# A change to a kernel

A Trainium2 kernel in raw Bass. Each change is traced through the code before it is run; then its result is given, and at the end why.

## The inputs

From the reference program:

~~~python
kernel_name = 'mk_perceiver_d1_seqx_r8_52d259'
~~~

The reference program's inputs, by name, type and shape:

~~~text
x: float32 [16, 32, 128]
ctx_1024: float32 [16, 512, 128]
mask_BxS2_bf1: bool [16, 512]
L0_xattn_ln1_s: float32 [128]
L0_xattn_ln1_b: float32 [128]
L0_xattn_lnc_s: float32 [128]
L0_xattn_lnc_b: float32 [128]
L0_xattn_Wq: float32 [128, 1024]
L0_xattn_Wkv: float32 [128, 2048]
L0_xattn_null_kv: float32 [2, 64]
L0_xattn_Wo: float32 [1024, 128]
L0_xattn_lno_s: float32 [128]
L0_xattn_lno_b: float32 [128]
L0_attn_w_qkv: float32 [128, 384]
L0_attn_b_qkv: float32 [384]
L0_attn_w_out: float32 [128, 128]
L0_attn_b_out: float32 [128]
L0_ffn_gate_w: float32 [128, 8]
L0_ffn_dense_1_w: float32 [8, 512, 128]
L0_ffn_dense_1_b: float32 [8, 512]
L0_ffn_dense_2_w: float32 [8, 128, 256]
L0_ffn_dense_2_b: float32 [8, 128]
~~~

## The kernel

This version passes the check below. Parts that the changes do not touch are left out, as marked.

~~~python
from contextlib import ExitStack
import concourse.bass as bass
from concourse import mybir
ALU = mybir.AluOpType
ACT = mybir.ActivationFunctionType
AX = mybir.AxisListType
F32 = mybir.dt.float32
I32 = mybir.dt.int32
BF16 = mybir.dt.bfloat16
U8 = mybir.dt.uint8
P = 128
B, N, C = 16, 32, 128
M = 512
H, D = 16, 64
GB = P // N
G = B // GB
T = M // P
HG = H // GB
KC = H * D // P
LD = C // 16
LR = 32 // LD
LJ = N + 1
PADS = 64 - N
E = 8
EB = 4
BODY_STEPS = 54
POOL_STEPS = 33
SCALE = H ** -0.5
BIG = 3e38
MAGIC = 0x5F3759DF
V_LN1S, V_LN1B, V_LNCS, V_LNCB, V_BQ, V_BK, V_BV, V_NK, V_NV = range(9)
V_B1 = 9
V_N = V_B1 + E * 4
K_ID, K_R, K_V, K_IOTA = 0, P, P + LR, 2 * P + LR
K_COLS = K_IOTA + E
def at(t, i):
    return t[i] if isinstance(i, int) else t[bass.ds(i, 1)].squeeze(0)
def col(t, i):
    return t[:, i] if isinstance(i, int) else t[:, bass.ds(i, 1)].squeeze(1)
class Chain:
    def __init__(self, eng, sem):
        self.eng, self.sem, self.n, self.base = eng, sem, 0, 0
    def link(self, ins):
        ins.then_inc(self.sem, 1)
        self.n += 1
        self.eng.wait_ge(self.sem, self.base + self.n)
    def loop(self, it, per_body):
        self.start = self.n
        self.base = it * per_body
        self.per_body = per_body
    def end(self, times):
        assert self.n - self.start == self.per_body, (self.n - self.start, self.per_body)
        self.n += (times - 1) * self.per_body
        self.base = 0
def inv_sqrt(eng, link, tmp, out, var, eps, n, stt):
    v, a = (t[:, 0:n] for t in tmp)
    link(eng.tensor_scalar(v, var, eps, None, ALU.add))
    link(eng.tensor_scalar(out.bitcast(I32), v.bitcast(I32), -0.5, float(MAGIC), ALU.mult, ALU.add))
    for _ in range(3):
        link(eng.tensor_tensor(a, out, out, ALU.mult))
        if stt:
            link(eng.scalar_tensor_tensor(a, a, -0.5, v, ALU.mult, ALU.mult))
            link(eng.scalar_tensor_tensor(out, a, 1.5, out, ALU.add, ALU.mult))
        else:
            link(eng.tensor_tensor(a, a, v, ALU.mult))
            link(eng.tensor_scalar(a, a, -0.5, 1.5, ALU.mult, ALU.add))
            link(eng.tensor_tensor(out, out, a, ALU.mult))
def perceiver(nc, x, ctx_in, mask, vec, rows, const, wqT, wkT, wvT, wv, wo, wqkv, wout, gate, w1, w2, b2, out):
    with ExitStack() as ctx:
        def sb(name, shape, dt=F32):
            return ctx.enter_context(nc.sbuf_tensor(name, shape, dt))
        def ps(name, shape=(P, 512)):
            return ctx.enter_context(nc.psum_tensor(name, list(shape), F32))
        def sem(name):
            return ctx.enter_context(nc.semaphore(name))
        X = sb("X", [P, G, C])
        VEC = sb("VEC", [P, V_N])
        ROWS = sb("ROWS", [P, 3, C])
        CON = sb("CON", [P, K_COLS])
        WqT = sb("WqT", [P, KC, C])
        WkT = sb("WkT", [P, KC, C])
        WvT = sb("WvT", [P, KC, C])
        Wv = sb("Wv", [P, H * D])
        Wo = sb("Wo", [P, KC, C])
# ... lines 85 to 88 left out
        CTX = sb("CTX", [P, B, T, C])
        MK8 = sb("MK8", [P, B, M], U8)
        MB = sb("MB", [P, 2, M], BF16)
        A = sb("A", [P, H, C])
        Bm = sb("Bm", [P, H, C])
        U = sb("U", [P, P])
        NVW = sb("NVW", [P, C])
        NKblk = sb("NKblk", [P, KC * P])
        NVblk = sb("NVblk", [P, KC * P])
        nvk = sb("nvk", [P, KC])
        xnT = sb("xnT", [P, G * P])
        sn_pad = sb("sn_pad", [P, G * P])
        SNR = sb("SNR", [P, B, N])
        rowtmp = sb("rowtmp", [P, G, C])
        NC = sb("NC", [P, GB, T, C])
        cnT = sb("cnT", [P, 2, M])
        QK = sb("QK", [P, GB, H, N])
        SM = sb("SM", [P, GB, HG, M])
        PT = sb("PT", [P, T, M])
        AC = sb("AC", [P, H, P])
        PNR = sb("PNR", [P, GB, N])
        PNT = sb("PNT", [P, P])
        OUT1 = sb("OUT1", [P, C])
        cstat = sb("cstat", [P, GB * T, 6])
        cmv = sb("cmv", [P, GB * T, 2])
        crs = sb("crs", [P, GB * T])
        cnm = sb("cnm", [P, GB * T])
# ... lines 116 to 126 left out
        nt_v = sb("nt_v", [P, GB * T])
        nt_a = sb("nt_a", [P, GB * T])
# ... lines 129 to 136 left out
        XR = sb("XR", [P, GB, LR, N])
# ... lines 138 to 142 left out
        SL = sb("SL", [P, 16, LJ])
        PL = sb("PL", [P, 16, N])
        PLT = sb("PLT", [P, 4, P])
# ... lines 146 to 168 left out
        pS = [ps("pS0"), ps("pS1")]
        pP = [ps("pP0"), ps("pP1")]
        pA, pC = ps("pA"), ps("pC")
        pM = [ps("pM0"), ps("pM1")]
        ld_x, ld_vec, ld_con, ld_rows = sem("ld_x"), sem("ld_vec"), sem("ld_con"), sem("ld_rows")
        ld_wq, ld_wk, ld_wvT, ld_wv, ld_wo = sem("ld_wq"), sem("ld_wk"), sem("ld_wvT"), sem("ld_wv"), sem("ld_wo")
        ld_ctx = [sem(f"ld_ctx{g}") for g in range(G)]
# ... lines 176 to 179 left out
        moments_ready = sem("moments_ready")
        out_inv = sem("out_inv")
        inv_ready = sem("inv_ready")
# ... lines 183 to 187 left out
        x_normed, xT_ready, xT_copied = sem("x_normed"), sem("xT_ready"), sem("xT_copied")
        nk_placed, u_ready, u_copied = sem("nk_placed"), sem("u_ready"), sem("u_copied")
        vb_ready, nv_placed, nvw_ready, nvw_copied = sem("vb_ready"), sem("nv_placed"), sem("nvw_ready"), sem("nvw_copied")
        wA_ready, wA_copied = sem("wA_ready"), sem("wA_copied")
        wB_ready, wB_copied = sem("wB_ready"), sem("wB_copied")
        masked = sem("masked")
        sn_ready, sn_copied, sn_rows = sem("sn_ready"), sem("sn_copied"), sem("sn_rows")
        ctx_normed, cT_ready, cT_copied = sem("ctx_normed"), sem("cT_ready"), sem("cT_copied")
# ... lines 196 to 213 left out
        def passed(eng, i):
            if not isinstance(i, int):
                eng.sem_inc(wait_passed[eng.engine], 1)
# ... lines 217 to 219 left out
        def _(sp):
            sp.dma_start(X[:, :, :], x.rearrange("(g p) c -> p g c", p=P)).then_inc(ld_x, 16)
            sp.dma_start(VEC[:, :], vec).then_inc(ld_vec, 16)
            sp.dma_start(CON[:, :], const).then_inc(ld_con, 16)
            sp.dma_start(WqT[:, :, :], wqT.rearrange("(k p) c -> p k c", p=P)).then_inc(ld_wq, 16)
            sp.dma_start(WkT[:, :, :], wkT.rearrange("(k p) c -> p k c", p=P)).then_inc(ld_wk, 16)
            for g in range(G):
                sp.dma_start(CTX[:, GB * g:GB * (g + 1), :, :],
                             ctx_in[GB * g * M:GB * (g + 1) * M, :].rearrange("(b p t) c -> p b t c", p=P, t=T)
                             ).then_inc(ld_ctx[g], 16)
                if g == 0:
                    sp.dma_start(Wv[:, :], wv).then_inc(ld_wv, 16)
                    sp.dma_start(WvT[:, :, :], wvT.rearrange("(k p) c -> p k c", p=P)).then_inc(ld_wvT, 16)
                    sp.dma_start(Wo[:, :, :], wo.rearrange("(k p) c -> p k c", p=P)).then_inc(ld_wo, 16)
            sp.dma_start(ROWS[:, :, :], rows.broadcast_to([P, 3, C])).then_inc(ld_rows, 16)
            sp.dma_start(Wqkv[:, :], wqkv).then_inc(ld_loc, 16)
            sp.dma_start(Wout[:, :], wout).then_inc(ld_loc, 16)
            sp.dma_start(Gate[:, :], gate).then_inc(ld_loc, 16)
            sp.dma_start(B2[:, :], b2).then_inc(ld_loc, 16)
            for e in range(E):
                if e >= EB:
                    sp.wait_ge(e_y, e - EB + 1)
                sp.dma_start(W1s[e % EB][:, :, :, :], w1[e]).then_inc(ld_e[e % EB], 16)
                sp.dma_start(W2s[e % EB][:, :, :], w2[e]).then_inc(ld_e[e % EB], 16)
            sp.wait_ge(e_yc, E + 1)
            sp.dma_start(out.rearrange("(g p) c -> p g c", p=P), X[:, :, :]).then_inc(st_out, 16)
            sp.wait_ge(st_out, 16)
        @block.gpsimd
        def _(pool):
            pool.memset(NKblk[:, :], 0.0).then_inc(blk_zero, 1)
            pool.memset(NVblk[:, :], 0.0).then_inc(blk_zero, 1)
            pool.memset(PNR[:, :, :], 0.0).then_inc(blk_zero, 1)
            def mask_bias(b, k):
                pool.tensor_copy(MB[:, k, :], col(MK8, b)).then_inc(mask_copied, 1)
                pool.wait_ge(mask_copied, b + 1)
                passed(pool, b)
                pool.tensor_scalar(MB[:, k, :], MB[:, k, :], BIG, -BIG, ALU.mult, ALU.add).then_inc(mask_ready, 1)
            ch = Chain(pool, pool_step)
            def link(ins):
                ch.link(ins)
                passed(pool, ch.base)
            def ctx_inv(k, pairs):
                c = slice(k * T, (k + 2) * T)
                pool.wait_ge(moments_ready, pairs)
                passed(pool, pairs)
                inv_sqrt(pool, link, (cn_v, cn_a), crs[:, c], cmv[:, c, 1], 1e-6, 2 * T, False)
                link(pool.tensor_tensor(cnm[:, c], cmv[:, c, 0], crs[:, c], ALU.mult))
                pool.tensor_scalar(cnm[:, c], cnm[:, c], -1.0, None, ALU.mult).then_inc(inv_ready, 1)
            def out_norm(g):
                xr = col(X, g)
                pool.wait_ge(out_inv, g + 1)
                passed(pool, g)
                link(pool.tensor_scalar(y1[:, :], OUT1[:, :], omv[:, 0:1], ors[:, :], ALU.subtract, ALU.mult))
                link(pool.tensor_tensor(y1[:, :], y1[:, :], ROWS[:, 0, :], ALU.mult))
                link(pool.tensor_tensor(y1[:, :], y1[:, :], ROWS[:, 1, :], ALU.add))
                pool.tensor_tensor(xr, xr, y1[:, :], ALU.add).then_inc(x1_ready, 1)
            pool.wait_ge(ld_mask, 16)
            mask_bias(0, 0)
            mask_bias(1, 1)
            ctx_inv(0, 1)
            ctx_inv(2, 2)
            def masks(b):
                for k in range(2):
                    pool.wait_ge(masked, (b + k - 1) * HG)
                    mask_bias(b + k, k)
            def body(it, first=False):
                masks(it * GB + 2)
                ctx_inv(0, it * 2 + 3)
                if not first:
                    out_norm(it - 1)
                masks(it * GB + 4)
                ctx_inv(2, it * 2 + 4)
            body(0, first=True)
            pool.wait_ge(ld_rows, 16)
            with pool.Fori(1, G - 1) as it:
                ch.loop(it - 1, POOL_STEPS)
                body(it)
            ch.end(G - 2)
            masks((G - 1) * GB + 2)
            out_norm(G - 2)
            out_norm(G - 1)
        @block.scalar
        def _(act):
            act.dma_start(MK8[:, :, :].rearrange("p b m -> p (b m)"), mask.broadcast_to([P, B * M])).then_inc(ld_mask, 16)
            def copy_cT(b, k, first=False):
                act.wait_ge(cT_ready, b + 1)
                if not first:
                    act.wait_ge(scores_ready, b * HG - HG)
                act.activation(cnT[:, k % 2, :], pC[:, :], ACT.Identity, bias=VEC[:, V_LNCB:V_LNCB + 1],
                               scale=VEC[:, V_LNCS:V_LNCS + 1]).then_inc(cT_copied, 1)
            def copy_qk(g, first=False):
                for q in range(HG):
                    act.wait_ge(qk_ready, g * HG + q + 1)
                    if q == 0 and not first:
                        act.wait_ge(scores_ready, g * GB * HG)
                    act.copy(QK[:, :, GB * q:GB * (q + 1), :].rearrange("p k h i -> p h k i"),
                             pM[q % 2][:, :].rearrange("p (h k i) -> p h k i", h=GB, k=GB)).then_inc(qk_copied, 1)
            def exps(b, k, quartets=range(HG)):
                if 0 in quartets:
                    act.wait_ge(shift_ready, b + 1)
                    act.activation(pn[:, k, :], snm[:, k, :], ACT.Exp).then_inc(exp_done, 1)
                for q in quartets:
                    act.activation(SM[:, k, q, :], SM[:, k, q, :], ACT.Exp, bias=negm[:, k, q:q + 1],
                                   scale=SCALE, accum_out=rsum[:, k, q:q + 1]).then_inc(exp_done, 1)
            def copy_pT(b, tiles, first=False):
                for t in tiles:
                    act.wait_ge(probsT_ready, b * T + t + 1)
                    if t == 0 and not first:
                        act.wait_ge(pv_ready, b)
                    act.copy(PT[:, t, :], pP[t % 2][:, :]).then_inc(pt_copied, 1)
            def ctx_apply(g, k):
                if k % 2 == 0:
                    act.wait_ge(inv_ready, g * 2 + k // 2 + 1)
                for t in range(T):
                    n = k * T + t
                    ins = act.activation(NC[:, k, t, :], col(CTX, g * GB + k)[:, t, :],
                                         ACT.Identity, bias=cnm[:, n:n + 1], scale=crs[:, n:n + 1])
                ins.then_inc(ctx_normed, 1)
            def copy_ac(b, k, reads=None):
                act.wait_ge(pv_ready, b + 1)
                if reads is not None:
                    act.wait_ge(out_ready, reads)
                act.activation(AC[:, :, N * k:N * k + N], pA[:, :].rearrange("p (h i) -> p h i", h=H), ACT.Identity,
                               bias=VEC[:, V_LNCB:V_LNCB + 1], scale=VEC[:, V_LNCS:V_LNCS + 1]).then_inc(ac_copied, 1)
            def copy_out(g):
                act.wait_ge(out_ready, g + 1)
                act.copy(OUT1[:, :], pC[:, 0:C]).then_inc(out_copied, 1)
            def copy_xgT(g):
                act.wait_ge(l_xT, g + 1)
                act.copy(xgT[:, :], pC[:, 0:P])
                act.copy(XR[:, :, :, :], pC[:, 0:P].rearrange("p (b i) -> p b i", b=GB).unsqueeze(2)
                         .broadcast_to([P, GB, LR, N])).then_inc(l_xTc, 1)
            def local_qk(g):
                act.wait_ge(l_k, g + 1)
                act.activation(qT[:, :], pM[0][:, 0:P], ACT.Identity, bias=qbias[:, :], scale=LD ** -0.5)
                for r in range(LR):
                    ins = act.activation(Kbd[:, :, r, 0:N], pM[0][:, P:2 * P].rearrange("p (b i) -> p b i", b=GB),
                                         ACT.Identity, bias=kbias[:, r:r + 1], scale=CON[:, K_R + r:K_R + r + 1])
                ins.then_inc(l_kc, 1)
            def local_exp(g):
                act.wait_ge(l_sub, g + 1)
                act.activation(SL[:, :, :], SL[:, :, :], ACT.Exp).then_inc(l_exp, 1)
            def copy_plT(g):
                act.wait_ge(l_pT, g + 1)
                act.copy(PLT[:, :, :].rearrange("p a b -> p (a b)"), pM[0][:, :]).then_inc(l_pTc, 1)
            def copy_heads(W, q, done):
                for e in range(2):
                    ins = act.copy(W[:, 4 * q + e:4 * q + 4:2, :],
                                   (pP, pS)[q % 2][e][:, 0:2 * C].rearrange("p (a c) -> p a c", a=2))
                ins.then_inc(done, 1)
            act.wait_ge(u_ready, 1)
            act.copy(U[:, :], pC[:, 0:P]).then_inc(u_copied, 1)
            for q in range(H // 4):
                act.wait_ge(wA_ready, q + 1)
                copy_heads(A, q, wA_copied)
            act.wait_ge(sn_ready, 1)
            act.copy(sn_pad[:, :], pM[0][:, :]).then_inc(sn_copied, 1)
            copy_qk(0, True)
            for q in range(H // 4):
                act.wait_ge(wB_ready, q + 1)
                copy_heads(Bm, q, wB_copied)
            act.wait_ge(nvw_ready, 1)
            act.copy(NVW[:, :], pC[:, 0:C]).then_inc(nvw_copied, 1)
            act.wait_ge(ld_vec, 16)
            for k in range(GB - 1):
                ctx_apply(0, k)
            copy_cT(0, 0, True)
            copy_cT(1, 1, True)
            exps(0, 0)
            copy_cT(2, 2)
            def body(it, first=False, last=False):
                for k in range(GB):
                    b = it * GB + k
                    ahead = HG if k < 2 else 2
                    if not (first and k == 0):
                        copy_ac(b - 1, (k - 1) % GB, it if k == 1 and not first else None)
                    if k == 2 and not first:
                        copy_xgT(it - 1)
                    if not (last and k == GB - 1):
                        exps(b + 1, (k + 1) % GB, range(ahead))
                    if not (last and k > 0):
                        ctx_apply(it + (k + 3) // GB, (k + 3) % GB)
                    if k == 0 and not first:
                        copy_out(it - 1)
                    if k == 1 and not last:
                        copy_qk(it + 1)
                    copy_pT(b, (0, 1), first and k == 0)
                    if not (last and k == GB - 1):
                        exps(b + 1, (k + 1) % GB, range(ahead, HG))
                    if k == 2 and not first:
                        local_qk(it - 1)
                    if not (last and k > 0):
                        copy_cT(b + 3, k + 1)
                    copy_pT(b, (2,))
                    if k == 3 and not first:
                        copy_plT(it - 1)
                    copy_pT(b, (3,))
                    if k == 2 and not first:
                        local_exp(it - 1)
            act.wait_ge(pad_ready, 1)
            body(0, first=True)
            with act.Fori(1, G - 1) as it:
                body(it)
            body(G - 1, last=True)
            copy_ac(B - 1, GB - 1)
            for stage in (copy_out, copy_xgT, local_qk, local_exp, copy_plT):
                stage(G - 1)
            act.wait_ge(f_T, 1)
            act.copy(fnT[:, :], pC[:, :]).then_inc(f_Tc, 1)
            act.wait_ge(f_gd, 1)
            act.activation(gp2[:, :], gd[:, :], ACT.Exp).then_inc(f_ge, 1)
            act.wait_ge(f_wT, 1)
            act.copy(gwT[:, :], pP[1][0:E, :]).then_inc(f_wTc, 1)
            with act.Fori(0, E) as e:
                for i in range(2):
                    act.wait_ge(e_hc, e * 2 + i + 3)
                    act.activation(hs[:, i, :], hg[:, i, :], ACT.Gelu_apprx_sigmoid).then_inc(e_sg, 1)
        @block.tensor
        def _(pe):
            def head_products(L, R, q, done):
                for a in range(2):
                    for e in range(2):
                        ins = pe.matmul((pP, pS)[q % 2][e][:, a * C:(a + 1) * C], L[64 * e:64 * e + 64, 2 * q + a, :],
                                        R[64 * e:64 * e + 64, 2 * q + a, :], start=True, stop=True)
                ins.then_inc(done, 1)
            pe.wait_ge(ld_wq, 16)
            pe.wait_ge(nk_placed, 1)
            for c in range(KC):
                ins = pe.matmul(pC[:, 0:P], WqT[:, c, :], NKblk[:, c * P:(c + 1) * P], start=(c == 0), stop=(c == KC - 1))
            ins.then_inc(u_ready, 1)
            pe.wait_ge(ld_wk, 16)
            for q in range(H // 4):
                if q >= 2:
                    pe.wait_ge(wA_copied, q - 1)
                head_products(WqT, WkT, q, wA_ready)
            pe.wait_ge(x_normed, 1)
            pe.wait_ge(ld_con, 16)
            for g in range(G):
                ins = pe.transpose(pM[1][:, g * P:(g + 1) * P], rowtmp[:, g, :], ident)
            ins.then_inc(xT_ready, 1)
            pe.wait_ge(xT_copied, 1)
            pe.wait_ge(u_copied, 1)
            pe.matmul(pM[0][:, :], U[:, :], xnT[:, :], start=True, stop=True).then_inc(sn_ready, 1)
            def qk(g, first=False):
                for q in range(HG):
                    if not (first and q < 2):
                        pe.wait_ge(qk_copied, g * HG + q - 1)
                    for h in range(4):
                        ins = pe.matmul(pM[q % 2][:, h * P:(h + 1) * P], A[:, 4 * q + h, :],
                                        xnT[:, bass.ds(g * P, P)], start=True, stop=True)
                    ins.then_inc(qk_ready, 1)
            def ctx_T(b, k, first=False):
                pe.wait_ge(ctx_normed, b + 1)
                if not first:
                    pe.wait_ge(cT_copied, b)
                for t in range(T):
                    ins = pe.transpose(pC[:, t * P:(t + 1) * P], NC[:, k, t, :], ident)
                ins.then_inc(cT_ready, 1)
            def scores(b, k, g, first=False):
                pe.wait_ge(cT_copied, b + 1)
                if k == 0:
                    pe.wait_ge(qk_copied, g * HG + HG)
                for q in range(HG):
                    if not (first and q < 2):
                        pe.wait_ge(masked, b * HG + q - 1)
                    pe.matmul(pS[q % 2][:, :], QK[:, k, 4 * q:4 * q + 4, :].rearrange("p h i -> p (h i)"),
                              cnT[:, k % 2, :], start=True, stop=True).then_inc(scores_ready, 1)
            def probs_T(b, k, t, first=False):
                if t == 0:
                    pe.wait_ge(probs_normed, b * HG + HG)
                if not (first and t < 2):
                    pe.wait_ge(pt_copied, b * T + t - 1)
                for q in range(HG):
                    ins = pe.transpose(pP[t % 2][:, q * P:(q + 1) * P], SM[:, k, q, t * P:(t + 1) * P], ident)
                ins.then_inc(probsT_ready, 1)
            def pv(b, k, t, first=False):
                if t == 0 and not first:
                    pe.wait_ge(ac_copied, b)
                pe.wait_ge(pt_copied, b * T + t + 1)
                ins = pe.matmul(pA[:, :], NC[:, k, t, :], PT[:, t, :], start=(t == 0), stop=(t == T - 1))
                if t == T - 1:
                    ins.then_inc(pv_ready, 1)
            pe.wait_ge(ld_wv, 16)
            pe.wait_ge(ld_vec, 16)
            for c in range(KC):
                ins = pe.matmul(pA[:, c:c + 1], Wv[:, c * P:(c + 1) * P], VEC[:, V_LNCB:V_LNCB + 1], start=True, stop=True)
            ins.then_inc(vb_ready, 1)
            pe.wait_ge(sn_copied, 1)
            pe.wait_ge(wA_copied, H // 4)
            qk(0, True)
            pe.wait_ge(ld_wvT, 16)
            pe.wait_ge(ld_wo, 16)
            for q in range(H // 4):
                if q >= 2:
                    pe.wait_ge(wB_copied, q - 1)
                head_products(WvT, Wo, q, wB_ready)
            pe.wait_ge(nv_placed, 1)
            for c in range(KC):
                ins = pe.matmul(pC[:, 0:C], NVblk[:, c * P:(c + 1) * P], Wo[:, c, :], start=(c == 0), stop=(c == KC - 1))
            ins.then_inc(nvw_ready, 1)
            pe.wait_ge(nvw_copied, 1)
            pe.wait_ge(wB_copied, H // 4)
            ctx_T(0, 0, True)
            scores(0, 0, 0, True)
            ctx_T(1, 1)
            scores(1, 1, 0)
            ctx_T(2, 2)
            def project(g, contexts):
                pe.wait_ge(cT_copied, contexts)
                pe.wait_ge(pnT_ready, g + 1)
                pe.wait_ge(ac_copied, g * GB + GB)
                for h in range(H):
                    pe.matmul(pC[:, 0:C], AC[:, h, :], Bm[:, h, :], start=(h == 0), stop=False)
                pe.matmul(pC[:, 0:C], PNT[:, :], NVW[:, :], start=False, stop=True).then_inc(out_ready, 1)
            def local_T(g, contexts):
                pe.wait_ge(cT_copied, contexts)
                pe.wait_ge(l_xn, g + 1)
                pe.transpose(pC[:, 0:P], xg[:, :], ident).then_inc(l_xT, 1)
            def local_qkv(g):
                pe.wait_ge(l_xTc, g + 1)
                pe.matmul(pM[0][:, 0:P], Wqkv[:, 0:C], xgT[:, :], start=True, stop=True)
                pe.matmul(pM[0][:, P:2 * P], Wqkv[:, C:2 * C], xgT[:, :], start=True, stop=True).then_inc(l_k, 1)
                for b in range(GB):
                    ins = pe.matmul(pM[1][:, b * C:(b + 1) * C], XR[:, b, :, :].rearrange("p r i -> p (r i)"),
                                    Wqkv[:, 2 * C:3 * C], start=True, stop=True)
                ins.then_inc(l_v, 1)
            def local_scores(g):
# ... lines 547 to 549 left out
                for half in range(2):
                    for b in range(GB):
                        for bank in range(2):
                            r = 2 * bank + half
                            ins = pe.matmul(pM[bank][N * b:N * b + N, half * LR * LJ:(half + 1) * LR * LJ],
                                            qT[32 * r:32 * r + 32, N * b:N * b + N],
                                            Kbd[32 * r:32 * r + 32, b, :, :].rearrange("p r j -> p (r j)"),
# ... lines 557 to 561 left out
            def local_pT(g):
                pe.wait_ge(l_p, g + 1)
                for r in range(4):
                    ins = pe.transpose(pM[0][:, r * P:(r + 1) * P],
                                       PL[:, 4 * r:4 * r + 4, :].rearrange("p h j -> p (h j)"), ident)
                ins.then_inc(l_pT, 1)
            def local_pv(g):
                pe.wait_ge(l_pTc, g + 1)
                passed(pe, g)
                for b in range(GB):
                    for r in range(4):
                        ins = pe.matmul(pM[1][32 * r:32 * r + 32, N * b:N * b + N], Vbd[:, b, 32 * r:32 * r + 32],
                                        PLT[:, r, N * b:N * b + N], start=True, stop=True)
                ins.then_inc(l_o, 1)
            def local_out(g):
                pe.wait_ge(l_oc, g + 1)
                pe.matmul(pM[1][:, P:2 * P], oT[:, :], Wout[:, :], start=True, stop=True).then_inc(l_y, 1)
            def body(it, first=False, last=False):
                for k in range(GB):
                    b = it * GB + k
                    if not (last and k >= GB - 2):
                        scores(b + 2, (k + 2) % GB, it + (k + 2) // GB)
                    if k == 0 and not first:
                        project(it - 1, b + 3)
                    if k == 1 and not last:
                        qk(it + 1)
                    if k == 2 and not first:
                        local_qkv(it - 1)
                    probs_T(b, k, 0, first and k == 0)
                    probs_T(b, k, 1, first and k == 0)
                    if not (last and k > 0):
                        if k == 0 and not first:
                            pe.wait_ge(out_copied, it)
                        if k == 2 and not first:
                            pe.wait_ge(l_xTc, it)
                        ctx_T(b + 3, (k + 3) % GB)
                    probs_T(b, k, 2)
                    pv(b, k, 0, first and k == 0)
                    if k == 3 and not first:
                        local_pT(it - 1)
                    probs_T(b, k, 3)
                    pv(b, k, 1)
                    if k == 2 and not first:
                        local_scores(it - 1)
                    if k == 3 and not first:
                        local_pv(it - 1)
                    pv(b, k, 2)
                    if k == 3 and not first:
                        local_out(it - 1)
                    pv(b, k, 3)
                    if k == 1 and not first:
                        local_T(it - 1, B if last else b + 4)
# ... lines 614 to 639 left out
            def hidden(e, s, loads):
                pe.wait_ge(ld_e[s], loads)
                for i in range(2):
                    pe.wait_ge(e_hc, e * 2 + i + 1)
                    for v in range(2):
                        ins = pe.matmul((pS, pP)[i][v][:, :], W1s[s][:, v, i, :], fnT[:, :], start=True, stop=True)
                    ins.then_inc(e_h, 1)
            def down(e, s):
                pe.wait_ge(e_hT, e * 2 + 2)
                pe.wait_ge(e_yc, e + 1)
                for g in range(G):
                    for i in range(2):
                        ins = pe.matmul(pA[:, g * C:(g + 1) * C], hT[:, i, g * P:(g + 1) * P], W2s[s][:, i, :],
                                        start=(i == 0), stop=(i == 1))
                ins.then_inc(e_y, 1)
# ... lines 655 to 661 left out
        def _(dve):
            ch = Chain(dve, dve_step)
            link = ch.link
            def norm_rows(dst, src, eps, n):
# ... lines 666 to 672 left out
                link(ins)
                inv_sqrt(dve, link, (nt_v, nt_a), xrs[:, 0:n], xmv[:, 0:n, 1], eps, n, True)
                for g in range(n):
                    ins = dve.tensor_scalar(dst(g), src(g), xmv[:, g, 0:1], xrs[:, g:g + 1], ALU.subtract, ALU.mult)
                return ins
            def place(blk, src, done):
                for e in range(2):
                    for kp in range(2):
                        start = kp * 192 + 32 * e
                        ins = dve.tensor_copy(blk[64 * e:64 * e + 64, start:start + 3 * 257 + 1:257], src(e, kp))
                ins.then_inc(done, 1)
            dve.wait_ge(ld_vec, 16)
            dve.wait_ge(blk_zero, 3)
            place(NKblk, lambda e, kp: VEC[64 * e:64 * e + 64, V_NK:V_NK + 1].broadcast_to([64, 4]), nk_placed)
            dve.wait_ge(ld_x, 16)
            link(norm_rows(lambda g: rowtmp[:, g, :], lambda g: X[:, g, :], 1e-5, G))
            norm_rows(lambda g: rowtmp[:, g, :], lambda g: rowtmp[:, g, :], 1e-6, G).then_inc(x_normed, 1)
            def ctx_stats(g, k):
                passed(dve, g)
                for t in range(T):
                    src = CTX[:, GB * g + k, t, :] if isinstance(g, int) else col(CTX, g * GB + k)[:, t, :]
                    ins = dve.bn_stats(cstat[:, k * T + t, :], src)
                return ins
            def ctx_moments(g, k):
                ctx_stats(g, k)
                link(ctx_stats(g, k + 1))
                passed(dve, ch.base)
                for i in range(k * T, (k + 2) * T):
                    ins = dve.bn_aggr(cmv[:, i, :], cstat[:, i, :])
                ins.then_inc(moments_ready, 1)
            dve.wait_ge(xT_ready, 1)
            dve.tensor_scalar(xnT[:, :], pM[1][:, :], VEC[:, V_LN1S:V_LN1S + 1], VEC[:, V_LN1B:V_LN1B + 1],
                              ALU.mult, ALU.add).then_inc(xT_copied, 1)
            dve.wait_ge(vb_ready, 1)
            link(dve.tensor_scalar(nvk[:, :], pA[:, 0:KC], -1.0, VEC[:, V_NV:V_NV + 1], ALU.mult, ALU.add))
            place(NVblk, lambda e, kp: nvk[64 * e:64 * e + 64, kp:KC:2], nv_placed)
            dve.wait_ge(ld_ctx[0], 16)
            for k in range(0, GB, 2):
                ctx_moments(0, k)
            dve.wait_ge(sn_copied, 1)
            link(dve.transpose(SNR[:, :, :].rearrange("p b g -> p (b g)"), sn_pad[:, :]))
            def mask_max(b, k):
                dve.wait_ge(mask_ready, b + 1)
                for q in range(HG):
                    dve.wait_ge(scores_ready, b * HG + q + 1)
                    passed(dve, b)
                    ins = dve.tensor_tensor_reduce(SM[:, k, q, :], pS[q % 2][:, :], MB[:, k % 2, :], 1.0, -BIG,
                                                   ALU.add, ALU.max, mrow[:, k, q:q + 1])
                    ins.then_inc(masked, 1)
                dve.wait_ge(masked, b * HG + HG)
                null = col(SNR, b)[:, 0:HG]
                link(dve.tensor_tensor(mx4[:, :], mrow[:, k, :], null, ALU.max))
                link(dve.tensor_scalar(negm[:, k, :], mx4[:, :], -SCALE, None, ALU.mult))
                dve.scalar_tensor_tensor(snm[:, k, :], null, SCALE, negm[:, k, :], ALU.mult,
                                         ALU.add).then_inc(shift_ready, 1)
            def sums(b, k):
                dve.wait_ge(exp_done, (b + 1) * (HG + 1))
                link(dve.tensor_tensor(lsum[:, :], rsum[:, k, :], pn[:, k, :], ALU.add))
                link(dve.reciprocal(rinv[:, k, :], lsum[:, :]))
                for q in range(HG):
                    dve.tensor_scalar(SM[:, k, q, :], SM[:, k, q, :], rinv[:, k, q:q + 1], None,
                                      ALU.mult).then_inc(probs_normed, 1)
                link(dve.tensor_tensor(PNR[:, k, 0:HG], pn[:, k, :], rinv[:, k, :], ALU.mult))
            def local_norm1(g):
                dve.wait_ge(out_copied, g + 1)
                passed(dve, g)
                link(dve.bn_stats(ostat[:, :], OUT1[:, :]))
                passed(dve, g)
                link(dve.bn_aggr(omv[:, :], ostat[:, :]))
                inv_sqrt(dve, link, (nt_v, nt_a), ors[:, :], omv[:, 1:2], 1e-6, 1, True)
                dve.sem_inc(out_inv, 1)
            def local_norm2(g):
                xr = col(X, g)
                dve.wait_ge(x1_ready, g + 1)
                norm_rows(lambda _: xg[:, :], lambda _: xr, 1e-5, 1).then_inc(l_xn, 1)
            def local_v(g):
                dve.wait_ge(l_v, g + 1)
                dve.tensor_tensor(Vbd[:, :, :], pM[1][:, :].rearrange("p (b c) -> p b c", b=GB),
                                  CON[:, K_V:K_V + C].unsqueeze(1).broadcast_to([P, GB, C]), ALU.mult).then_inc(l_vc, 1)
            def local_max(g):
                dve.wait_ge(l_s1, g * 2 + 2)
                views = [pM[i][:, 0:2 * LR * LJ].rearrange("p (h j) -> p h j", j=LJ) for i in range(2)]
                for i in range(2):
                    ins = dve.tensor_reduce(lmax[:, 8 * i:8 * i + 8], views[i], AX.X, ALU.max)
                link(ins)
                for i in range(2):
                    ins = dve.tensor_tensor(SL[:, 8 * i:8 * i + 8, :], views[i],
                                            lmax[:, 8 * i:8 * i + 8].unsqueeze(2).broadcast_to([P, 8, LJ]),
                                            ALU.subtract)
                ins.then_inc(l_sub, 1)
            def local_probs(g):
                dve.wait_ge(l_exp, g + 1)
                link(dve.tensor_scalar(SL[:, :, N:LJ], SL[:, :, N:LJ], float(PADS), None, ALU.mult))
                link(dve.tensor_reduce(lden[:, :], SL[:, :, :], AX.X, ALU.add))
                link(dve.reciprocal(lrec[:, :], lden[:, :]))
                dve.tensor_tensor(PL[:, :, :], SL[:, :, 0:N], lrec[:, :].unsqueeze(2).broadcast_to([P, 16, N]),
                                  ALU.mult).then_inc(l_p, 1)
            def local_o(g):
                dve.wait_ge(l_o, g + 1)
                dve.tensor_scalar(oT[:, :], pM[1][:, 0:P], VEC[:, V_BV:V_BV + 1], None, ALU.add).then_inc(l_oc, 1)
            def local_add(g):
                xr = col(X, g)
                dve.wait_ge(l_y, g + 1)
                link(dve.tensor_tensor(xr, xr, pM[1][:, P:2 * P], ALU.add))
                link(dve.tensor_tensor(xr, xr, ROWS[:, 2, :], ALU.add))
            mask_max(0, 0)
            mask_max(1, 1)
            sums(0, 0)
            for g in range(1, G):
                dve.wait_ge(ld_ctx[g], 16)
            dve.wait_ge(ld_rows, 16)
            dve.tensor_scalar(qbias[:, :], VEC[:, V_BQ:V_BQ + 1], LD ** -0.5, None, ALU.mult)
            link(dve.tensor_scalar(kbias[:, :], CON[:, K_R:K_R + LR], VEC[:, V_BK:V_BK + 1], None, ALU.mult))
            for b in range(GB):
                ins = dve.tensor_copy(Kbd[:, b, :, N], kbias[:, :])
            ins.then_inc(pad_ready, 1)
            def body(it, first=False, last=False):
                for k in range(GB):
                    b = it * GB + k
                    if not (last and k >= GB - 2):
                        mask_max(b + 2, (k + 2) % GB)
                    if k == 2 and not first:
                        local_v(it - 1)
                    if k == 3 and not first:
                        local_probs(it - 1)
                    if k == GB - 1:
                        if not first:
                            dve.wait_ge(out_ready, it)
                        dve.transpose(PNT[:, :], PNR[:, :, :].rearrange("p k g -> p (k g)")).then_inc(pnT_ready, 1)
                        dve.wait_ge(pnT_ready, it + 1)
                    if not last and k == 0:
                        ctx_moments(it + 1, 0)
                    if not (last and k == GB - 1):
                        sums(b + 1, (k + 1) % GB)
                    if k == 1 and not first:
                        local_norm2(it - 1)
                    if not last and k == 1:
                        ctx_moments(it + 1, 2)
                    if k == 0 and not first:
                        local_norm1(it - 1)
                    if k == 2 and not first:
                        local_max(it - 1)
                    if k == 3 and not first:
                        local_o(it - 1)
                        local_add(it - 1)
            body(0, first=True)
            with dve.Fori(1, G - 1) as it:
                ch.loop(it - 1, BODY_STEPS)
                body(it)
            ch.end(G - 2)
            body(G - 1, last=True)
            for stage in (local_norm1, local_norm2, local_v, local_max, local_probs, local_o, local_add):
                stage(G - 1)
            norm_rows(lambda g: fn[:, g, :], lambda g: X[:, g, :], 1e-5, G).then_inc(f_n, 1)
            dve.tensor_scalar(b1v[:, :, :], VEC[:, V_B1:V_B1 + 4 * E].rearrange("p (e v i) -> p e v i", v=2, i=2)[:, :, 1, :],
                              1.0, None, ALU.add)
            dve.wait_ge(f_g, 1)
            link(dve.tensor_copy(gt[:, :, :].rearrange("p g e -> p (g e)"), pP[0][:, 0:G * E]))
            def bc(t):
                return t[:, :].unsqueeze(2).broadcast_to([P, G, E])
            def first_best(src, m, one_hot):
                link(dve.tensor_reduce(m[:, :], src[:, :, :], AX.X, ALU.max))
                link(dve.tensor_tensor(g_a[:, :, :], src[:, :, :], bc(m), ALU.is_equal))
                link(dve.tensor_tensor(g_a[:, :, :], g_a[:, :, :],
                                       CON[:, K_IOTA:K_IOTA + E].unsqueeze(1).broadcast_to([P, G, E]), ALU.mult))
                link(dve.tensor_reduce(gi[:, :], g_a[:, :, :], AX.X, ALU.max))
                link(dve.tensor_tensor(one_hot[:, :, :], g_a[:, :, :], bc(gi), ALU.is_equal))
            first_best(gt, gm1, g_is1)
            link(dve.scalar_tensor_tensor(g_rest[:, :, :], g_is1[:, :, :], -BIG, gt[:, :, :], ALU.mult, ALU.add))
            first_best(g_rest, gm2, g_is2)
            dve.tensor_tensor(gd[:, :], gm2[:, :], gm1[:, :], ALU.subtract).then_inc(f_gd, 1)
            dve.wait_ge(f_ge, 1)
            link(dve.tensor_scalar(gp1[:, :], gp2[:, :], 1.0, None, ALU.add))
            link(dve.reciprocal(gp1[:, :], gp1[:, :]))
            link(dve.tensor_tensor(gp2[:, :], gp2[:, :], gp1[:, :], ALU.mult))
            link(dve.tensor_tensor(g_is1[:, :, :], g_is1[:, :, :], bc(gp1), ALU.mult))
            link(dve.tensor_tensor(g_is2[:, :, :], g_is2[:, :, :], bc(gp2), ALU.mult))
            link(dve.tensor_tensor(gw[:, :, :], g_is1[:, :, :], g_is2[:, :, :], ALU.add))
            dve.sem_inc(f_w, 1)
            dve.wait_ge(f_b, 1)
            dve.tensor_tensor(X[:, :, :].rearrange("p g c -> p (g c)"), X[:, :, :].rearrange("p g c -> p (g c)"),
                              pA[:, :], ALU.add).then_inc(e_yc, 1)
            def clip(e):
                for i in range(2):
                    dve.wait_ge(e_h, e * 2 + i + 1)
                    bias = VEC[:, bass.ds(e * 4 + V_B1 + i, 1)]
                    dve.tensor_scalar(hg[:, i, :], (pS, pP)[i][0][:, :], bias, 9.0, ALU.add, ALU.min)
                    dve.tensor_scalar(hv[:, i, :], (pS, pP)[i][1][:, :], col(b1v, e)[:, i:i + 1], -8.0, ALU.add,
                                      ALU.max).then_inc(e_hc, 1)
            def swiglu(e, first=False):
                for i in range(2):
                    dve.wait_ge(e_sg, e * 2 + i + 1)
                    if i == 0 and not first:
                        dve.wait_ge(e_y, e)
                    dve.scalar_tensor_tensor(hT[:, i, :], hv[:, i, :], 10.0, hs[:, i, :], ALU.min,
                                             ALU.mult).then_inc(e_hT, 1)
            def add_expert(e):
                dve.wait_ge(e_y, e + 1)
                dve.wait_ge(e_yc, e + 1)
                for g in range(G):
                    ins = dve.scalar_tensor_tensor(X[:, g, :], pA[:, g * C:(g + 1) * C], gw[:, g, bass.ds(e, 1)],
                                                   X[:, g, :], ALU.mult, ALU.add)
                ins.then_inc(e_yc, 1)
# ... lines 876 to 886 left out
def kernel(**inputs):
# ... lines 888 to 916 left out
    aps = [nc.dram_tensor(n, v.shape, mybir.dt.from_np(v.dtype), kind="ExternalInput").ap() for n, v in arrays.items()]
    out = nc.dram_tensor("out_dram", (B * N, C), F32, kind="ExternalOutput").ap()
# ... lines 919 to 922 left out
~~~

## The check

Each version is built for the chip and then run in the instruction-level simulator with its race detector on. The run must end, and the outputs must be finite and agree with the reference within bounds. A version can fail by a data race, a semaphore race, a deadlock, NaN or inf, wrong values, a read of memory that it has not written, or a refusal by the build. The simulator fills memory that was never written with NaN and refuses most reads of bytes that still belong to an earlier tile.

## Change 1, to the kernel above

~~~diff
--- before.py
+++ after.py
@@ -276,19 +276,17 @@
             pool.wait_ge(ld_mask, 16)
             mask_bias(0, 0)
             mask_bias(1, 1)
-            ctx_inv(0, 1)
-            ctx_inv(2, 2)
             def masks(b):
                 for k in range(2):
                     pool.wait_ge(masked, (b + k - 1) * HG)
                     mask_bias(b + k, k)
             def body(it, first=False):
                 masks(it * GB + 2)
-                ctx_inv(0, it * 2 + 3)
+                ctx_inv(0, it * 2 + 1)
                 if not first:
                     out_norm(it - 1)
                 masks(it * GB + 4)
-                ctx_inv(2, it * 2 + 4)
+                ctx_inv(2, it * 2 + 2)
             body(0, first=True)
             pool.wait_ge(ld_rows, 16)
             with pool.Fori(1, G - 1) as it:
@@ -329,7 +327,7 @@
                     act.copy(PT[:, t, :], pP[t % 2][:, :]).then_inc(pt_copied, 1)
             def ctx_apply(g, k):
                 if k % 2 == 0:
-                    act.wait_ge(inv_ready, g * 2 + k // 2 + 1)
+                    act.wait_ge(inv_ready, g * 2 + k // 2 - 1)
                 for t in range(T):
                     n = k * T + t
                     ins = act.activation(NC[:, k, t, :], col(CTX, g * GB + k)[:, t, :],
@@ -362,42 +360,42 @@
             def copy_plT(g):
                 act.wait_ge(l_pT, g + 1)
                 act.copy(PLT[:, :, :].rearrange("p a b -> p (a b)"), pM[0][:, :]).then_inc(l_pTc, 1)
-            def copy_heads(W, q, done):
+            def copy_heads(W, banks, q, done):
                 for e in range(2):
                     ins = act.copy(W[:, 4 * q + e:4 * q + 4:2, :],
-                                   (pP, pS)[q % 2][e][:, 0:2 * C].rearrange("p (a c) -> p a c", a=2))
+                                   banks[q % 2][e][:, 0:2 * C].rearrange("p (a c) -> p a c", a=2))
                 ins.then_inc(done, 1)
             act.wait_ge(u_ready, 1)
             act.copy(U[:, :], pC[:, 0:P]).then_inc(u_copied, 1)
             for q in range(H // 4):
                 act.wait_ge(wA_ready, q + 1)
-                copy_heads(A, q, wA_copied)
+                copy_heads(A, (pP, pS), q, wA_copied)
+            act.wait_ge(xT_ready, 1)
+            act.activation(xnT[:, :], pM[1][:, :], ACT.Identity, bias=VEC[:, V_LN1B:V_LN1B + 1],
+                           scale=VEC[:, V_LN1S:V_LN1S + 1]).then_inc(xT_copied, 1)
             act.wait_ge(sn_ready, 1)
             act.copy(sn_pad[:, :], pM[0][:, :]).then_inc(sn_copied, 1)
             copy_qk(0, True)
+            copy_cT(0, 0, True)
             for q in range(H // 4):
                 act.wait_ge(wB_ready, q + 1)
-                copy_heads(Bm, q, wB_copied)
+                copy_heads(Bm, (pP, pM), q, wB_copied)
+            exps(0, 0)
+            copy_cT(1, 1, True)
             act.wait_ge(nvw_ready, 1)
-            act.copy(NVW[:, :], pC[:, 0:C]).then_inc(nvw_copied, 1)
-            act.wait_ge(ld_vec, 16)
-            for k in range(GB - 1):
-                ctx_apply(0, k)
-            copy_cT(0, 0, True)
-            copy_cT(1, 1, True)
-            exps(0, 0)
+            act.copy(NVW[:, :], pA[:, 0:C]).then_inc(nvw_copied, 1)
             copy_cT(2, 2)
             def body(it, first=False, last=False):
                 for k in range(GB):
                     b = it * GB + k
-                    ahead = HG if k < 2 else 2
+                    ahead = HG if k < 2 else HG - 1
                     if not (first and k == 0):
                         copy_ac(b - 1, (k - 1) % GB, it if k == 1 and not first else None)
                     if k == 2 and not first:
                         copy_xgT(it - 1)
                     if not (last and k == GB - 1):
                         exps(b + 1, (k + 1) % GB, range(ahead))
-                    if not (last and k > 0):
+                    if not (first and k == 0 or last and k > 0):
                         ctx_apply(it + (k + 3) // GB, (k + 3) % GB)
                     if k == 0 and not first:
                         copy_out(it - 1)
@@ -436,10 +434,10 @@
                     act.activation(hs[:, i, :], hg[:, i, :], ACT.Gelu_apprx_sigmoid).then_inc(e_sg, 1)
         @block.tensor
         def _(pe):
-            def head_products(L, R, q, done):
+            def head_products(L, R, banks, q, done):
                 for a in range(2):
                     for e in range(2):
-                        ins = pe.matmul((pP, pS)[q % 2][e][:, a * C:(a + 1) * C], L[64 * e:64 * e + 64, 2 * q + a, :],
+                        ins = pe.matmul(banks[q % 2][e][:, a * C:(a + 1) * C], L[64 * e:64 * e + 64, 2 * q + a, :],
                                         R[64 * e:64 * e + 64, 2 * q + a, :], start=True, stop=True)
                 ins.then_inc(done, 1)
             pe.wait_ge(ld_wq, 16)
@@ -451,7 +449,7 @@
             for q in range(H // 4):
                 if q >= 2:
                     pe.wait_ge(wA_copied, q - 1)
-                head_products(WqT, WkT, q, wA_ready)
+                head_products(WqT, WkT, (pP, pS), q, wA_ready)
             pe.wait_ge(x_normed, 1)
             pe.wait_ge(ld_con, 16)
             for g in range(G):
@@ -507,23 +505,23 @@
             pe.wait_ge(sn_copied, 1)
             pe.wait_ge(wA_copied, H // 4)
             qk(0, True)
+            ctx_T(0, 0, True)
+            scores(0, 0, 0, True)
             pe.wait_ge(ld_wvT, 16)
             pe.wait_ge(ld_wo, 16)
             for q in range(H // 4):
                 if q >= 2:
                     pe.wait_ge(wB_copied, q - 1)
-                head_products(WvT, Wo, q, wB_ready)
+                head_products(WvT, Wo, (pP, pM), q, wB_ready)
+            ctx_T(1, 1)
+            scores(1, 1, 0)
             pe.wait_ge(nv_placed, 1)
             for c in range(KC):
-                ins = pe.matmul(pC[:, 0:C], NVblk[:, c * P:(c + 1) * P], Wo[:, c, :], start=(c == 0), stop=(c == KC - 1))
+                ins = pe.matmul(pA[:, 0:C], NVblk[:, c * P:(c + 1) * P], Wo[:, c, :], start=(c == 0), stop=(c == KC - 1))
             ins.then_inc(nvw_ready, 1)
+            ctx_T(2, 2)
             pe.wait_ge(nvw_copied, 1)
             pe.wait_ge(wB_copied, H // 4)
-            ctx_T(0, 0, True)
-            scores(0, 0, 0, True)
-            ctx_T(1, 1)
-            scores(1, 1, 0)
-            ctx_T(2, 2)
             def project(g, contexts):
                 pe.wait_ge(cT_copied, contexts)
                 pe.wait_ge(pnT_ready, g + 1)
@@ -699,18 +697,24 @@
                 passed(dve, ch.base)
                 for i in range(k * T, (k + 2) * T):
                     ins = dve.bn_aggr(cmv[:, i, :], cstat[:, i, :])
-                ins.then_inc(moments_ready, 1)
-            dve.wait_ge(xT_ready, 1)
-            dve.tensor_scalar(xnT[:, :], pM[1][:, :], VEC[:, V_LN1S:V_LN1S + 1], VEC[:, V_LN1B:V_LN1B + 1],
-                              ALU.mult, ALU.add).then_inc(xT_copied, 1)
+                return ins
+            def first_norm(k):
+                link(ctx_moments(0, k))
+                c = slice(k * T, (k + 2) * T)
+                inv_sqrt(dve, link, (nt_v, nt_a), crs[:, c], cmv[:, c, 1], 1e-6, 2 * T, True)
+                for b in (k, k + 1):
+                    for t in range(T):
+                        i = b * T + t
+                        ins = dve.tensor_scalar(NC[:, b, t, :], CTX[:, b, t, :], cmv[:, i, 0:1], crs[:, i:i + 1],
+                                                ALU.subtract, ALU.mult)
+                    ins.then_inc(ctx_normed, 1)
+            dve.wait_ge(ld_ctx[0], 16)
+            first_norm(0)
+            dve.wait_ge(sn_copied, 1)
+            link(dve.transpose(SNR[:, :, :].rearrange("p b g -> p (b g)"), sn_pad[:, :]))
             dve.wait_ge(vb_ready, 1)
             link(dve.tensor_scalar(nvk[:, :], pA[:, 0:KC], -1.0, VEC[:, V_NV:V_NV + 1], ALU.mult, ALU.add))
             place(NVblk, lambda e, kp: nvk[64 * e:64 * e + 64, kp:KC:2], nv_placed)
-            dve.wait_ge(ld_ctx[0], 16)
-            for k in range(0, GB, 2):
-                ctx_moments(0, k)
-            dve.wait_ge(sn_copied, 1)
-            link(dve.transpose(SNR[:, :, :].rearrange("p b g -> p (b g)"), sn_pad[:, :]))
             def mask_max(b, k):
                 dve.wait_ge(mask_ready, b + 1)
                 for q in range(HG):
@@ -776,6 +780,7 @@
                 link(dve.tensor_tensor(xr, xr, pM[1][:, P:2 * P], ALU.add))
                 link(dve.tensor_tensor(xr, xr, ROWS[:, 2, :], ALU.add))
             mask_max(0, 0)
+            first_norm(2)
             mask_max(1, 1)
             sums(0, 0)
             for g in range(1, G):
@@ -801,13 +806,13 @@
                         dve.transpose(PNT[:, :], PNR[:, :, :].rearrange("p k g -> p (k g)")).then_inc(pnT_ready, 1)
                         dve.wait_ge(pnT_ready, it + 1)
                     if not last and k == 0:
-                        ctx_moments(it + 1, 0)
+                        ctx_moments(it + 1, 0).then_inc(moments_ready, 1)
                     if not (last and k == GB - 1):
                         sums(b + 1, (k + 1) % GB)
                     if k == 1 and not first:
                         local_norm2(it - 1)
                     if not last and k == 1:
-                        ctx_moments(it + 1, 2)
+                        ctx_moments(it + 1, 2).then_inc(moments_ready, 1)
                     if k == 0 and not first:
                         local_norm1(it - 1)
                     if k == 2 and not first:
~~~

### Trace

1. Hunks in order.
- Pool: the two preamble `ctx_inv` calls go; in `body` the `moments_ready` thresholds become `it * 2 + 1` and `it * 2 + 2`.
- ScalarE `ctx_apply`: the `inv_ready` threshold falls by 2.
- ScalarE preamble: `copy_heads` takes `banks` (Bm uses `(pP, pM)`). ScalarE now writes `xnT` from `pM[1]`. `copy_cT(0)` precedes the Bm copies, `exps(0, 0)` precedes `copy_cT(1)`, and `NVW` comes from `pA`. `wait_ge(ld_vec, 16)` and the first `ctx_apply` calls go.
- ScalarE body: `ahead` is 3 for k >= 2; `ctx_apply` is skipped at first, k == 0.
- TensorE: `head_products` takes `banks`. Scores 0 move before the Bm products, scores 1 after them, NVW goes to `pA`, and `ctx_T(2, 2)` comes before the `nvw_copied` wait.
- VectorE: `first_norm` writes `crs` and `NC` and increments `ctx_normed`. The xnT write goes, the `moments_ready` increment moves to the callers, and `first_norm(2)` sits between masks 0 and 1.

2. Do the `moments_ready` counts agree? VectorE now increments only in `body`: it=0 gives 1 (k=0) and 2 (k=1), for group 1. Pool in it=0 waits for 1 and 2; in it=1 for 3 and 4, which are group 2. The last increments come in it=2, values 5 and 6, and the Pool loop `Fori(1, G - 1)` ends with 5 and 6. They agree.

3. `inv_ready`: Pool makes 1 and 2 in it=0. ScalarE `ctx_apply(1, 0)` waits for 2+0-1=1, `ctx_apply(1, 2)` for 2, `ctx_apply(2, 0)` for 3, `ctx_apply(3, 2)` for 6. No call with g=0 is left: body(0) k=0 would have been `ctx_apply(0, 3)` and is skipped. Its context 3 comes from `first_norm(2)`.

4. `ctx_normed` has two incrementing engines. VectorE gives one per context: 2 from `first_norm(0)`, 2 from `first_norm(2)`. ScalarE gives the fifth in `ctx_apply(1, 0)`, body(0) k=1. Can the fifth land before the fourth? ScalarE waits for `inv_ready` 1, Pool for `moments_ready` 1, which a later VectorE instruction raises. That instruction follows `first_norm(2)` with several chained waits between, and the Trainium skill's "PSUM — Partial Sum Buffer" states that the VectorE queue is strict FIFO. PE's waits at 1 to 4 can therefore be met by VectorE alone.

5. Pool's rewriting of `crs[:, 0:8]` and `cnm`: in it=0 it follows `moments_ready` 1, after both `first_norm` reads of `crs`. In it=1, `masks(6)` waits for `masked` 24, so contexts 0 to 5 were scored; context 5 needed `ctx_normed` 6, which is `ctx_apply(1, 1)`, the last reader of that half. The second half waits for 32, hence after `ctx_apply(1, 3)`. VectorE's rewriting of `cmv[0:8]` in it=1 comes after `mask_max(6)`, whose `mask_ready` 7 follows Pool's first `ctx_inv`. Ordered.

6. NC: VectorE writes slots 0 to 3. ScalarE overwrites slot 0 in body(0) k=1, after `copy_ac(0, 0)` waited `pv_ready` 1; slot 1 is overwritten at k=2 after `pv_ready` 2. PE's transposes precede their pv. The WAW against VectorE is closed by step 4's chain.

7. `first_norm` dependencies on its own engine. The skill's "VectorE: DVE Perf Modes" warns that a read-after-write of a statistic is stale without a semaphore. `link(ctx_moments(0, k))` waits for the last `bn_aggr`; inside, `link(ctx_stats(g, k + 1))` waits for the statistics. Every `inv_sqrt` step is linked, including the last write to `crs`. The temporaries `nt_v`/`nt_a` are `GB * T` = 16 wide and n is 8. Operands are SBUF fp32, all from partition 0. `CTX` group 0 is covered by `ld_ctx[0]`.

8. Does ScalarE read `VEC` unordered without `ld_vec`? Its first VEC read, the xnT activation, comes after `u_ready`; PE raised that after `nk_placed`, which VectorE raised after `dve.wait_ge(ld_vec, 16)`. The order carries over. For xnT itself, `bias` and `scale` are [P,1], input `pM[1]` 512 columns, output 512. PE waits `xT_copied` before reading xnT and before qk overwrites `pM[1]`.

9. PSUM banks in the TensorE preamble. `scores(0)` writes pS after `wA_copied` 4, so the last A reads are over; q=2 and q=3 wait for `masked` 1 and 2. Bm q=0 writes pP, whose A reads also ended. Bm q=1 writes pM[0] and pM[1]: is the QK copy over? `scores(0, 0, 0, True)` has k == 0 and waits `qk_copied` 4. q=2 and q=3 wait `wB_copied` 1 and 2. Halves e=0 and e=1 (different row tiles) go to different banks. `scores(1)` waits `masked` 3, 4, 5, 6, which protects both pS banks.

10. pA: the vb columns are read by VectorE into `nvk`; the link and `place` precede `nv_placed`, and PE waits for it before NVW. The first matmul has start. ScalarE reads after `nvw_ready`, and PE waits `nvw_copied` before body(0), whose pv(0) skips the `ac_copied` wait. pC now carries only ctx_T: T(1) waits `cT_copied` 1, T(2) waits 2. After U the first transpose is behind `u_copied`.

11. Entry to body(0): `wB_copied` 4 is waited, so `probs_T` on pP with no `pt_copied` wait is guarded, and so is `qk(1)` on pM, whose own thresholds 3 and 4 would not protect against the Bm reads.

12. Is there a cycle in the preamble? ScalarE: U, A, xnT, sn, QK0, cT0 (needs `ctx_normed` 1, which VectorE gives without anything from ScalarE). PE scores 0 q=2 needs mask_max(0), which needs sn_copied, vb_ready and `mask_ready` 1; all come earlier on their engines. PE then issues the Bm products, with ScalarE copying. ScalarE `exps(0, 0)` needs `shift_ready` 1: available. PE ctx_T(1) needs `ctx_normed` 2, from `first_norm(0)`. ScalarE cT1, then scores 1 q=3 needs `masked` 6 from mask_max(1), after `first_norm(2)`, which waits for no peer. PE NVW, then ctx_T(2) needs `cT_copied` 2 and `ctx_normed` 3. ScalarE copies NVW, then cT2 needs `cT_ready` 3 and `scores_ready` 4. PE proceeds. VectorE `sums(0, 0)` needs `exp_done` 5, given earlier. No cycle.

13. body(0) k=0: PE `ctx_T(3, 3)` needs `ctx_normed` 4, already from VectorE, and `cT_copied` 3. `ahead` = 3 moves one exp earlier; `exps` waits only on `shift_ready`, in its range(ahead) call, and `range(3, 4)` completes the quartet. `exp_done` stays 5 per context. At last, k=2 (b=14), the mask for 15 was made at k=1.

14. VectorE step counts: the loop body of `ctx_moments` has the same single link; `then_inc` on the returned `bn_aggr` is not a link. Inside `first_norm` the same instruction gets only the chain increment. The `last` body calls none. BODY_STEPS 54 and POOL_STEPS 33 stay, since the removals are outside the loops.

15. Lines in `kernel`, `local_scores` and `norm_rows` are partly left out, but the diff does not alter them. No fault was found. The riskiest new access is the Bm product into `pM` at q=1 right behind the QK copies; `pe.wait_ge(qk_copied, g * HG + HG)` in scores 0 closes it. The two-engine `ctx_normed` count comes second, closed by `moments_ready` after `first_norm(2)`. The forecast is that the version passes.

Verdict before the run: it passes the check (chance of passing: 90 in 100).

### Result

The version passed the check.

## Why change 1 passed

A near version read memory that it had not written, or went out of bounds:

~~~text
RuntimeError: Attempt to read data for sbuf tensor cnm (id: 45) accessed memory that's uninitialized
~~~

From that version to this one:

~~~diff
--- before.py
+++ after.py
@@ -396,5 +396,5 @@
                     if not (last and k == GB - 1):
                         exps(b + 1, (k + 1) % GB, range(ahead))
-                    if not (last and k > 0):
+                    if not (first and k == 0 or last and k > 0):
                         ctx_apply(it + (k + 3) // GB, (k + 3) % GB)
                     if k == 0 and not first:
@@ -699,9 +699,9 @@
                     ins = dve.bn_aggr(cmv[:, i, :], cstat[:, i, :])
                 return ins
-            def first_norm(k, n):
+            def first_norm(k):
                 link(ctx_moments(0, k))
                 c = slice(k * T, (k + 2) * T)
                 inv_sqrt(dve, link, (nt_v, nt_a), crs[:, c], cmv[:, c, 1], 1e-6, 2 * T, True)
-                for b in range(k, k + n):
+                for b in (k, k + 1):
                     for t in range(T):
                         i = b * T + t
@@ -710,5 +710,5 @@
                     ins.then_inc(ctx_normed, 1)
             dve.wait_ge(ld_ctx[0], 16)
-            first_norm(0, 2)
+            first_norm(0)
             dve.wait_ge(sn_copied, 1)
             link(dve.transpose(SNR[:, :, :].rearrange("p b g -> p (b g)"), sn_pad[:, :]))
@@ -781,5 +781,5 @@
                 link(dve.tensor_tensor(xr, xr, ROWS[:, 2, :], ALU.add))
             mask_max(0, 0)
-            first_norm(2, GB - 2)
+            first_norm(2)
             mask_max(1, 1)
             sums(0, 0)
~~~

The easiest place to break is context 3 of group 0. Change 1 removes Pool's preamble `ctx_inv(0, 1)` and `ctx_inv(2, 2)`, so nothing writes `cnm` until Pool's `body(0)`. At `first` with k = 0, `ctx_apply(it + (k + 3) // GB, (k + 3) % GB)` is `ctx_apply(0, 3)`. Since 3 is odd, it has no `inv_ready` wait, and it would read `cnm[:, n:n + 1]` for n = 12 to 15. The guard `if not (first and k == 0 or last and k > 0)` skips it, and `first_norm(2)` supplies NC slots 2 and 3 on VectorE with subtract and multiply, using no `cnm`.

The near version lacks `first and k == 0`, and its message names uninitialized `cnm`. Its `first_norm(2, GB - 2)` already covered contexts 2 and 3, because GB is 4, so the extra call was a surplus reader. In the kernel before the change the call was sound: the preamble `ctx_inv(2, 2)` wrote `cnm[:, 8:16]`, and `ctx_apply(0, 2)` waited for `inv_ready` 2 first.

The deciding rule, that memory must be written before it is read, comes from the check and the message. The remaining calls start at `ctx_apply(1, 0)`, behind `inv_ready` 1, which Pool raises with its last write of `cnm[:, 0:8]`.

On a chip. No chip run of this version is shown, and a pass in the simulator leaves that open.

The trace in hindsight. The forecast was right. Step 3 decided it: it found that the first call left is for group 1 and that `ctx_apply(0, 3)` is skipped, its context coming from `first_norm(2)`. It did not say that the skipped call would read unwritten `cnm`, and step 15 ranked the `pM` reuse as riskiest, while the near version's run broke at this guard. The pass bears out steps 4, 9 and 12 under the checker: the `ctx_normed` count, the bank reuse and the absence of a cycle. Step 15 set aside `kernel`, `local_scores` and `norm_rows`, partly left out, and no conclusion rested on a guess.

To carry over. When a preamble stage moves to another engine and its old producer is removed, evaluate every remaining call of the old consumer at its first trip, and check that each either is skipped or waits for a producer that still exists.
